# A change to a kernel

A Trainium2 kernel in Tile for eight cores. Each change is traced through the code before it is run; then its result is given, and at the end why.

## The inputs

From the reference program:

~~~python
kernel_name = 'mk_conv_attn_hybrid_d2_conv_nchw384_bd3b13'
~~~

The reference program's inputs, by name, type and shape, before any split over the cores:

~~~text
x: bfloat16 [8, 384, 32, 32]
L0_conv_norm_w: bfloat16 [384]
L0_conv_in_proj_w: bfloat16 [768, 384]
L0_conv_conv1d_w: bfloat16 [384, 4]
L0_conv_conv1d_b: bfloat16 [384]
L0_conv_x_proj_w: bfloat16 [56, 384]
L0_conv_dt_proj_w: bfloat16 [384, 24]
L0_conv_dt_proj_b: bfloat16 [384]
L0_conv_A_log: bfloat16 [384, 16]
L0_conv_D_param: bfloat16 [384]
L0_conv_out_proj_w: bfloat16 [384, 384]
L0_conv_scale_mod: bfloat16 [1]
L0_conv_dw_w: bfloat16 [384, 3, 3]
L0_conv_dw_b: bfloat16 [384]
L0_conv_res_scale: bfloat16 [1]
L1_attn_Wq: bfloat16 [384, 384]
L1_attn_bq: bfloat16 [384]
L1_attn_Wk: bfloat16 [384, 384]
L1_attn_bk: bfloat16 [384]
L1_attn_Wv: bfloat16 [384, 384]
L1_attn_bv: bfloat16 [384]
L1_attn_Wo: bfloat16 [384, 384]
L1_attn_bo: bfloat16 [384]
L1_ffn_c_fc_1: bfloat16 [1536, 32]
L1_ffn_c_fc_2: bfloat16 [1, 12]
L1_ffn_c_proj_1: bfloat16 [32, 1536]
L1_ffn_c_proj_2: bfloat16 [12, 1]
~~~

## The kernel

This version passes the check below. Parts that the changes do not touch are left out, as marked.

~~~python
from contextlib import ExitStack
import concourse.bass as bass
from concourse import mybir
ACT = mybir.ActivationFunctionType
ALU = mybir.AluOpType
AX = mybir.AxisListType
ET = mybir.EngineType
BF = mybir.dt.bfloat16
F32 = mybir.dt.float32
PSUM = bass.MemoryType.PSUM
C, T, N, R, H = 384, 1024, 16, 24, 6
J = 3
CHUNKS = [(0, 512), (512, 256), (768, 256)]
POSTS = [(0, 256), (256, 256), (512, 256), (768, 128), (896, 128)]
PB = (2, 2, 2)
P0 = "L0_conv_"
EXPLN = "natural_log_exp_and_others"
def input_shard_spec():
    return {"x": (("core_a", "core_b", "hbm"), None, None, None)}
def rev(ap):
    return ap[:, ::-1]
def pipe(items, stages, deep, mark=None):
    n, k = len(items), len(stages)
    held = [None] * n
    if deep:
        for step in range(n + k - 1):
            for s in range(k - 1, -1, -1):
                i = step - s
                if 0 <= i < n:
                    held[i] = stages[s](items[i], held[i])
            yield mark
        return
    for i in range(n):
        held[i] = stages[0](items[i], None)
        if k > 2 and i:
            stages[2](items[i - 1], held[i - 1])
        yield mark
        held[i] = stages[1](items[i], held[i])
        yield
    if k > 2:
        stages[2](items[-1], held[-1])
        yield
class Plan:
    def __init__(self):
        self.clk = {k: 0.0 for k in "VAGP"}
        self.rd = {}
        self.acc = {}
        self.slot = {}
        self.fill = None
        self.m = 0.0
    def reset(self):
        self.__init__()
    def alloc(self, tile, ring, bufs):
        name = tile[:].tensor.name
        ring.append(name)
        self.slot[name] = self.acc.get(ring[-1 - bufs], 0.0) if len(ring) > bufs else 0.0
        return tile
    def cost(self, key, nm, out, ins, n):
        if key == "P":
            return n * 0.53
        if key == "A":
            return n * 0.86 + 70
        if key == "G":
            return n * 2.03 + 60
        if nm == "tensor_tensor_scan":
            return n * 2.13 + 40
        slow = any(a.space == PSUM or a.dtype == F32 for a in [out] + ins)
        return n * (1.05 if slow else 0.56) + 60
    def keep_busy(self, start, a):
        t = max(self.rd.get(v.tensor.name, 0.0) for v in a[1:3])
        if start:
            t = max(t, self.slot.get(a[0].tensor.name, 0.0))
        while t - self.clk["P"] > 150:
            self.fill()
            self.clk["P"] += 80
    def note(self, key, nm, a, k):
        aps = [v for v in list(a) + list(k.values()) if hasattr(v, "tensor") and hasattr(v, "free_size")]
        if not aps or nm == "dma_start":
            self.clk[key] += 60
            return
        out = k["out"] if "out" in k else aps[0]
        ins = [v for v in aps if v is not out]
        n = max(v.free_size() for v in aps) if nm == "reduce_max" else out.free_size()
        t = self.clk[key]
        for v in ins:
            t = max(t, self.rd.get(v.tensor.name, 0.0))
        if key == "P" and k.get("start"):
            t = max(t, self.slot.pop(out.tensor.name, 0.0))
        f = t + self.cost(key, nm, out, ins, n)
        self.clk[key] = f
        self.rd[out.tensor.name] = f + (180 if key == "P" else 120)
        for v in aps:
            self.acc[v.tensor.name] = f + 100
        self.m = max(self.m, f + 150)
class Eng:
    def __init__(self, e, key, plan):
        self.e, self.key, self.plan = e, key, plan
    def __getattr__(self, nm):
        f = getattr(self.e, nm)
        def g(*a, **k):
            if self.key == "P" and self.plan.fill is not None:
                self.plan.keep_busy(k.get("start"), a)
            r = f(*a, **k)
            self.plan.note(self.key, nm, a, k)
            return r
        return g
def kernel(tc, ins, outs):
    nc = tc.nc
    plan = Plan()
    V, A, G, PE = (Eng(e, k, plan) for e, k in ((nc.vector, "V"), (nc.scalar, "A"), (nc.gpsimd, "G"), (nc.tensor, "P")))
    SP = nc.sync
    out = outs[0]
    X = {k: v[tuple(slice(None) for _ in v.shape)] for k, v in ins.items()}
    es, es_bw, es_pro, es_main = ExitStack(), ExitStack(), ExitStack(), ExitStack()
    pool = lambda st, name, bufs=1, **k: st.enter_context(tc.tile_pool(name=name, bufs=bufs, **k))
    con = pool(es, "con")
    dram = pool(es, "dram", 1, space=bass.MemoryType.DRAM)
    bw = pool(es_bw, "bw", 1, side="right")
    main = pool(es_main, "main")
    pro = pool(es_pro, "pro")
    es_ps = ExitStack()
    px = pool(es_ps, "px", 2, space=PSUM, reuse_waits="tile")
    pyp = pool(es_ps, "py", 1, space=PSUM, reuse_waits="tile")
    pm1 = pool(es_ps, "pm1", 2, space=PSUM, reuse_waits="tile")
    where = {k: pro for k in ("win", "xpw", "dtw", "sq")}
    where["dg1"] = main
    where.update({k: bw for k in ("wo_m", "pj1", "fc1", "dww", "dwd", "xpad", "uf", "ub", "dl1", "duT1", "c1d", "upad",
                                  "winT", "xpT", "dtT", "rstd", "rstb", "c1w", "alog", "Dd", "f2", "p2", "hsb", "nwC",
                                  "dtr", "crow", "du")})
    def T_(shape, dt, name):
        return where.get(name, con).tile(shape, dt, name=name)
    H2 = [slice(0, 512), slice(512, 1024)]
    x_sb = T_([128, J, T], BF, "x_sb")
    xin = X["x"][0].rearrange("c h w -> c (h w)").rearrange("(j p) t -> p j t", p=128)
    win = T_([128, 6, C], BF, "win")
    wr = X[P0 + "in_proj_w"].rearrange("(m p) c -> p m c", p=128)
    SP.dma_start(out=win[:, :3, :], in_=wr[:, :3, :])
    A.dma_start(out=x_sb[:, :, H2[1]], in_=xin[:, :, H2[1]])
    def col(name, key, w=1, eng=SP):
        t = T_([128, J, w], BF, name)
        src = X[key]
        if len(src.shape) == 1:
            a = src.rearrange("(j p o) -> p j o", p=128, o=1)
        elif len(src.shape) == 2:
            a = src.rearrange("(j p) k -> p j k", p=128)
        else:
            a = src.rearrange("(j p) a b -> p j (a b)", p=128)
        eng.dma_start(out=t[:], in_=a)
        return t
    normw = col("normw", P0 + "norm_w", 1, G)
    c1w = col("c1w", P0 + "conv1d_w", 4, A)
    c1b = col("c1b", P0 + "conv1d_b", 1, G)
    xpw = T_([56, C], BF, "xpw")
    SP.dma_start(out=xpw[:], in_=X[P0 + "x_proj_w"])
    dtw = col("dtw", P0 + "dt_proj_w", R, A)
    dtb = col("dtb", P0 + "dt_proj_b", 1, SP)
    alog = col("alog", P0 + "A_log", N, A)
    SP.dma_start(out=x_sb[:, :, H2[0]], in_=xin[:, :, H2[0]])
    SP.dma_start(out=win[:, 3:, :], in_=wr[:, 3:, :])
    Dp = col("Dp", P0 + "D_param")
    dww = col("dww", P0 + "dw_w", 9)
    dwb = col("dwb", P0 + "dw_b")
    sc2 = T_([128, 2], BF, "sc2")
    SP.dma_start(out=sc2[:, 0:1], in_=X[P0 + "scale_mod"].rearrange("(a b) -> a b", a=1).broadcast_to([128, 1]))
    SP.dma_start(out=sc2[:, 1:2], in_=X[P0 + "res_scale"].rearrange("(a b) -> a b", a=1).broadcast_to([128, 1]))
    f2 = T_([128, 12], BF, "f2")
    p2 = T_([128, 12], BF, "p2")
    late = {}
    def late_loads():
        late["wo_m"] = col("wo_m", P0 + "out_proj_w", C)
        fc1 = late["fc1"] = T_([128, 12, 32], BF, "fc1")
        SP.dma_start(out=fc1[:], in_=X["L1_ffn_c_fc_1"].rearrange("(m p) i -> p m i", p=128))
        pj1 = late["pj1"] = T_([32, 1536], BF, "pj1")
        SP.dma_start(out=pj1[:], in_=X["L1_ffn_c_proj_1"])
        SP.dma_start(out=f2[:], in_=X["L1_ffn_c_fc_2"].broadcast_to([128, 12]))
        SP.dma_start(out=p2[:], in_=X["L1_ffn_c_proj_2"].rearrange("a b -> b a").broadcast_to([128, 12]))
        for k in ("bq", "bk", "bv", "bo"):
            late[k] = col(k, "L1_attn_" + k)
    Wq, Wk, Wv, Wo = (T_([128, J, C], BF, k) for k in ("Wq", "Wk", "Wv", "Wo"))
    def big_loads():
        for t_, k in ((Wq, "Wq"), (Wk, "Wk"), (Wv, "Wv"), (Wo, "Wo")):
            SP.dma_start(out=t_[:], in_=X["L1_attn_" + k].rearrange("(j p) k -> p j k", p=128))
# ... lines 183 to 185 left out
    eps6 = T_([128, 1], F32, "eps6")
    nwC, c1b_f, dtb_f, dwb_f, bo_f, bk_f, bq_f, hb = (T_([128, J, 1], F32, n) for n in (
        "nwC", "c1b_f", "dtb_f", "dwb_f", "bo_f", "bk_f", "bq_f", "hb"))
    negA = T_([128, J, N], F32, "negA")
    c1d = T_([128, J, 4, 128], BF, "c1d")
    Dd = T_([128, J, 1, 128], BF, "Dd")
    dwd = T_([128, J, 9, 128], BF, "dwd")
    rsd = T_([128, J, 128], BF, "rsd")
    upad = T_([128, J, T + 6], BF, "upad")
    xpad = T_([128, J, 34, 34], BF, "xpad")
    sz = T_([128, J, T], BF, "sz")
    uf = T_([128, J, T], BF, "uf")
    ub = T_([128, J, T], BF, "ub")
    dl = [T_([128, J, T], F32, "dl%d" % d) for d in range(2)]
    duT = [T_([128, 8, C], BF, "duT%d" % d) for d in range(2)]
    Bt = [T_([128, 8, N], F32, "Bt%d" % d) for d in range(2)]
    cdram = [dram.tile([N, T], BF, name="cdram%d" % d) for d in range(2)]
    winT = T_([128, J, 2 * C], BF, "winT")
    xpT = T_([128, J, 56], BF, "xpT")
    dtT = T_([R, C], BF, "dtT")
    rstd = T_([128, 512], F32, "rstd")
    rstb = T_([128, T], BF, "rstb")
    ybs = T_([128, J, T], BF, "ybs")
    woT = T_([128, J, C], BF, "woT")
    RT = T_([128, 2, C], BF, "RT")
# ... lines 211 to 217 left out
    hsb = T_([128, N], BF, "hsb")
# ... lines 219 to 224 left out
    xn = lambda j, hf: xpad[:, j, 1 + hf * 16:17 + hf * 16, 1:33]
    def mkdiag(dst, src, w):
        G.affine_select(out=dst, in_=src[:, :, None].broadcast_to([128, w, 128]),
                        pattern=[[0, w], [-1, 128]], base=0, channel_multiplier=1,
                        compare_op=ALU.is_equal, fill=0.0)
    turn1 = [0]
    def pm(dt=F32, w=512, both=False):
        turn1[0] += 1
        if both and turn1[0] % 2:
            t_ = px.tile([128, 1024], F32, name="xp", tag="xp")
            return t_[:, :w] if dt == F32 else t_[:].bitcast(BF)[:, :w]
        return pm1.tile([128, w], dt, name="pm", tag="pm")
    def in_proj(m, hf, b=False):
        ps = pm(both=b)
        for j in range(J):
            PE.matmul(ps[:, :512], winT[:, j, m * 128:(m + 1) * 128], x_sb[:, j, H2[hf]],
                      start=(j == 0), stop=(j == J - 1))
        return ps
    def in_ev(m, hf, ps):
        V.tensor_tensor(upad[:, m, 3 + hf * 512:515 + hf * 512], ps[:, :512], rstd[:], ALU.mult)
    def ms(hf):
        V.tensor_tensor(sq, x_sb[:, :, H2[hf]], x_sb[:, :, H2[hf]], ALU.mult)
        ss = pm()
        for j in range(J):
            PE.matmul(ss[:], ones[:], sq[:, j, :], start=(j == 0), stop=(j == J - 1))
        A.activation(rstd[:], ss[:], ACT.Ln, bias=eps6[:], scale=1.0 / C)
        A.activation(rstd[:], rstd[:], ACT.Exp, scale=-0.5)
    def conv(d, m, hf, b=False):
        ps = pm(both=b)
        for k in range(4):
            o = hf * 512 + (k if d == 0 else 6 - k)
            PE.matmul(ps[:, :512], c1d[:, m, k, :], upad[:, m, o:o + 512], start=(k == 0), stop=(k == 3))
        return ps
    def xproj(u, hf):
        ps = pm()
        for j in range(J):
            PE.matmul(ps[:56, :], xpT[:, j, :], u[:, j, H2[hf]], start=(j == 0), stop=(j == J - 1))
        return ps
    def xp_ev(d, hf, ps, e1, e2):
        e1(dtr[:, H2[hf]], ps[32:56, :])
        e2(crow[:, H2[hf]], ps[:16, :])
        SP.dma_start(out=cdram[d][:, H2[hf]], in_=crow[:, H2[hf]])
    def bproj(u, hf):
        ps = pm()
        for c in range(4):
            for j in range(J):
                o = hf * 512 + c * 128
                PE.matmul(ps[:, c * N:(c + 1) * N], u[:, j, o:o + 128], xpT[:, j, 16:32],
                          start=(j == 0), stop=(j == J - 1))
        return ps
    def b_ev(d, hf, ps, e):
        e(Bt[d][:, hf * 4:hf * 4 + 4, :].rearrange("p c n -> p (c n)"), ps[:, :4 * N])
    def dtproj(j, hf, b=False):
        ps = pm(both=b)
        PE.matmul(ps[:, :512], dtT[:, j * 128:(j + 1) * 128], dtr[:, H2[hf]], start=True, stop=True)
        return ps
    def du_tr(d, u, j, hf, eng, cp):
        du = bw.tile([128, 512], BF, name="du", tag="du", bufs=2)
        eng.tensor_tensor(du[:], dl[d][:, j, H2[hf]], u[:, j, H2[hf]], ALU.mult)
        yield
        tp = pm(BF, 1024)
        for c in range(4):
            PE.transpose(tp[:, c * 128:(c + 1) * 128], du[:, c * 128:(c + 1) * 128], ident[:])
        yield
        cp(duT[d][:, hf * 4:hf * 4 + 4, j * 128:(j + 1) * 128], tp[:, :512].rearrange("p (c e) -> p c e", c=4))
        yield
    LOOKB = 3
    gmb = [False]
    t_py = [None]
# ... lines 294 to 299 left out
    G.affine_select(out=ident[:], in_=ident[:], pattern=[[-1, 128]], base=0, channel_multiplier=1,
                    compare_op=ALU.is_equal, fill=0.0)
# ... lines 302 to 311 left out
    for j in range(J):
# ... lines 313 to 317 left out
        else:
            (A.activation(winT[:, j, :C], tp[:, :C], ACT.Copy, scale=nwC[:, j, :]) if j == 1 else
             V.tensor_scalar(winT[:, j, :C], tp[:, :C], nwC[:, j, :], None, ALU.mult))
    ms(1)
    pss = [in_proj(m, 1, True) for m in range(J)]
# ... lines 323 to 327 left out
    tq = tp[:, :C].rearrange("p (j e) -> p j e", j=J)
    A.copy(xpT[:, :, 0:16], tq[:, :, 40:56])
    A.copy(xpT[:, :, 16:32], tq[:, :, 24:40])
    A.copy(xpT[:, :, 32:56], tq[:, :, 0:24])
    V.tensor_copy(dtb_f[:], dtb[:])
    tp = pm(BF, 1024, True)
    for j in range(J):
        PE.transpose(tp[:R, j * 128:(j + 1) * 128], dtw[:, j, :], ident[:])
    V.tensor_copy(dtT[:], tp[:R, :C])
    for m in range(J):
        ps = conv(1, m, 1, True)
        A.activation(ub[:, m, H2[1]], ps[:, :512], ACT.Silu, bias=c1b_f[:, m, :])
    xp_ev(1, 1, xproj(ub, 1), V.tensor_copy, A.copy)
    bps = bproj(ub, 1)
    for j in range(J):
        ps = dtproj(j, 1, True)
        A.activation(dl[1][:, j, H2[1]], ps[:, :512], ACT.Softplus, bias=dtb_f[:, j, :])
        if j == 0:
            b_ev(1, 1, bps, V.tensor_copy)
            for _ in du_tr(1, ub, 0, 1, V, V.tensor_copy):
                pass
    A.preload_act_table_set(EXPLN)
    A.activation(negA[:], alog[:], ACT.Exp)
    V.tensor_scalar(negA[:], negA[:], -1.0, None, ALU.mult)
    def dg_block(nb, hf):
        for c in range(hf * 4, hf * 4 + 4):
            mkdiag(dg1[:, c, nb * 4:nb * 4 + 4, :], Bt[1][:, c, nb * 4:nb * 4 + 4], 4)
    dg_block(0, 1)
    es_pro_open = [True]
    dAp = hp = cbp = None
    class Tb:
        def __init__(s, j, n, t0, L):
            s.j, s.n, s.t0, s.L = j, n, t0, L
            s.ts = slice(t0, t0 + L)
        def feedA(s):
            s.dA = dAp.tile([128, s.L], F32, name="dA", tag="dA")
            A.activation(s.dA[:], dl[1][:, s.j, s.ts], ACT.Exp, scale=negA[:, s.j, s.n:s.n + 1])
        def feedC(s):
            s.cb = cbp.tile([128, s.L], BF, name="cb", tag="cb")
            SP.dma_start(out=s.cb[:], in_=cdram[1][s.n:s.n + 1, s.ts].broadcast_to([128, s.L]))
        def feedP(s):
            s.xp = px.tile([128, 1024], F32, name="xp", tag="xp")
            for c in range(s.L // 128):
                PE.matmul(s.xp[:, c * 128:(c + 1) * 128], duT[1][:, s.t0 // 128 + c, s.j * 128:(s.j + 1) * 128],
                          dg1[:, s.t0 // 128 + c, s.n, :], start=True, stop=True)
        def scan(s):
            s.h = hp.tile([128, s.L], BF, name="h", tag="h")
            init = hsb[:, s.n:s.n + 1] if s.j == 0 and s.t0 == 0 else 0.0
            V.tensor_tensor_scan(rev(s.h[:]), rev(s.dA[:]), rev(s.xp[:, :s.L]), init, ALU.mult, ALU.add)
        def ymul(s, eng):
            s.pr = hp.tile([128, s.L], BF, name="pr", tag="pr")
            eng.tensor_tensor(s.pr[:], s.h[:], s.cb[:], ALU.mult)
            if s.j == 0 and s.t0:
                A.copy(hsb[:, s.n:s.n + 1], s.h[:, 0:1])
        def yred(s):
            if s.n == 0 and s.t0 + s.L == T:
                t_py[0] = pyp.tile([128, T], F32, name="py", tag="py")
            py = t_py[0]
            for o in range(0, s.L, 512):
                PE.matmul(py[:, s.t0 + o:s.t0 + o + 512], ident[:], s.pr[:, o:o + 512], start=s.n == 0, stop=False)
            if s.n == N - 1 and s.t0 == 0:
                for q in H2:
                    PE.matmul(py[:, q], Dd[:, s.j, 0, :], ub[:, s.j, q], start=False, stop=False)
                    PE.matmul(py[:, q], Dd[:, s.j, 0, :], uf[:, s.j, q], start=False, stop=True)
                A.copy(ybs[:, s.j, :], py[:])
    def bg_lo():
        V.tensor_copy(rstb[:, H2[1]], rstd[:])
        ms(0)
        yield
        V.tensor_copy(rstb[:, H2[0]], rstd[:])
        for m in range(J):
            ps = in_proj(m, 0)
            yield
            in_ev(m, 0, ps)
            if m == 0:
                dg_block(1, 1)
        for m in range(J):
            ps = conv(1, m, 0)
            yield
            A.activation(ub[:, m, H2[0]], ps[:], ACT.Identity, bias=c1b_f[:, m, :])
        dg_block(2, 1)
        yield
        gmb[0] = True
        A.activation(ub[:, :, H2[0]], ub[:, :, H2[0]], ACT.Silu)
        A.preload_act_table_set(EXPLN)
        gmb[0] = False
        yield
        ps = xproj(ub, 0)
        pb = bproj(ub, 0)
        yield
        xp_ev(1, 0, ps, A.copy, A.copy)
        b_ev(1, 0, pb, A.copy)
        yield
        for j in range(J):
            ps = dtproj(j, 0)
            yield
            A.activation(dl[1][:, j, H2[0]], ps[:], ACT.Identity, bias=dtb_f[:, j, :])
        dg_block(3, 1)
        yield
        gmb[0] = True
        A.activation(dl[1][:, :, H2[0]], dl[1][:, :, H2[0]], ACT.Softplus)
        A.preload_act_table_set(EXPLN)
        gmb[0] = False
        yield
        dg_block(0, 0)
        yield from du_tr(1, ub, 0, 0, V, A.copy)
        mark["lo"] = True
        for nb in range(1, 4):
            dg_block(nb, 0)
            yield
            yield
        late_loads()
        for j in (1, 2):
            for hf in (1, 0):
                yield from du_tr(1, ub, j, hf, V, A.copy)
            mark[j] = True
    def bg_rest():
        tz = bw.tile([128, J, 128], BF, name="tz")
        for m in range(J, 2 * J):
            tp = pm(BF, 1024)
            for j in range(J):
                PE.transpose(tp[:, j * 128:(j + 1) * 128], win2[:, m - J, j * 128:(j + 1) * 128], ident[:])
            yield
            for j in range(J):
                A.activation(winT[:, j, m * 128:(m + 1) * 128], tp[:, j * 128:(j + 1) * 128], ACT.Copy,
                             scale=nwC[:, j, :])
        for j in range(J):
            mkdiag(Dd[:, j, :, :], Dp[:, j, :], 1)
        V.tensor_tensor(dww[:], dww[:], nwC[:].broadcast_to([128, J, 9]), ALU.mult)
        for j in range(J):
            for hf in range(2):
                V.tensor_tensor(xn(j, hf), x32(x_sb[:, j, H2[hf]]), x32(rstb[:, H2[hf]]), ALU.mult)
            yield
            mkdiag(dwd[:, j], dww[:, j, :], 9)
        V.tensor_scalar(hb[:], dwb[:], 0.5, None, ALU.mult)
        for m in range(J):
            for hf in range(2):
                ps = pm()
                for j in range(J):
                    PE.matmul(x32(ps[:]), winT[:, j, C + m * 128:C + (m + 1) * 128], xn(j, hf),
                              start=(j == 0), stop=(j == J - 1))
                yield
                A.copy(sz[:, m, H2[hf]], ps[:])
                ps = conv(0, m, hf)
                yield
                A.activation(uf[:, m, H2[hf]], ps[:], ACT.Identity, bias=c1b_f[:, m, :])
        yield
        gmb[0] = True
        A.activation(uf[:], uf[:], ACT.Silu)
        A.preload_act_table_set(EXPLN)
        gmb[0] = False
        mark["uf"] = True
        yield
        yield
        yield
        gmb[0] = True
        A.activation(sz[:], sz[:], ACT.Silu)
        A.preload_act_table_set(EXPLN)
        gmb[0] = False
        yield
        for j in range(J):
            for hf in range(2):
                ps = pm()
                for kk in range(9):
                    dy, dx = kk // 3, kk % 3
                    PE.matmul(x32(ps[:]), dwd[:, j, kk, :],
                              xpad[:, j, hf * 16 + dy:hf * 16 + dy + 16, dx:dx + 32],
                              start=(kk == 0), stop=(kk == 8))
                    if kk == 4:
                        yield
                yield
                A.activation(th[:, j, H2[hf]], ps[:], ACT.Identity, bias=hb[:, j, :], scale=0.5)
        G.tensor_tensor(cs[:], sc2[:, 0:1], sc2[:, 1:2], ALU.mult)
        r2 = bw.tile([128, J, 1], F32, name="r2")
        V.tensor_scalar(r2[:], nwC[:], sc2[:, 1:2], 0.5, ALU.mult, ALU.mult)
        for j in range(J):
            V.tensor_scalar(rsd[:, j, :], ident[:], r2[:, j, :], None, ALU.mult)
        yield
        gmb[0] = True
        A.activation(th, th, ACT.Tanh)
        A.preload_act_table_set(EXPLN)
        gmb[0] = False
        yield
        yield
        for j in range(J):
            for hf in range(2):
                s = H2[hf]
                V.tensor_tensor(x32(th[:, j, s]), x32(th[:, j, s]), xn(j, hf), ALU.mult)
                yield
                ps = pm()
                PE.matmul(ps[:], rsd[:, j, :], th[:, j, s], start=True, stop=False)
                PE.matmul(x32(ps[:]), rsd[:, j, :], xn(j, hf), start=False, stop=False)
                PE.matmul(ps[:], ident[:], x_sb[:, j, s], start=False, stop=True)
                yield
                A.copy(x_sb[:, j, s], ps[:])
        for hf in range(2):
            ps = xproj(uf, hf)
            pb = bproj(uf, hf)
            yield
            xp_ev(0, hf, ps, A.copy, A.copy)
            b_ev(0, hf, pb, A.copy)
        yield
        for j in range(J):
            for hf in range(2):
                ps = dtproj(j, hf)
                yield
                A.activation(dl[0][:, j, H2[hf]], ps[:], ACT.Identity, bias=dtb_f[:, j, :])
        yield
        gmb[0] = True
        A.activation(dl[0][:], dl[0][:], ACT.Softplus)
        A.preload_act_table_set(EXPLN)
        gmb[0] = False
        yield
        for j in range(J):
            for hf in range(2):
                yield from du_tr(0, uf, j, hf, V, A.copy)
        big_loads()
        wo_m, fc1, pj1 = late["wo_m"], late["fc1"], late["pj1"]
        for a, n in ((late["bo"], bo_f), (late["bk"], bk_f)):
            V.tensor_copy(n[:], a[:])
        V.tensor_scalar(bq_f[:], late["bq"][:], 0.125, None, ALU.mult)
        for m_, sg_ in ((mts, 1), (mst, -1)):
# ... lines 550 to 552 left out
        yield
        for k, src in enumerate((f2, p2)):
            A.copy(RT[:, k, :].rearrange("p (a b) -> p a b", b=12), src[:, None, :].broadcast_to([128, 32, 12]))
            G.affine_select(out=RT[:, k, :], in_=RT[:, k, :], pattern=[[1, C]], base=0, channel_multiplier=-12,
# ... lines 557 to 560 left out
        for j in range(J):
            tp = pm(BF, 1024)
            for o in range(J):
                PE.transpose(tp[:, o * 128:(o + 1) * 128], wo_m[:, o, j * 128:(j + 1) * 128], ident[:])
            yield
            A.activation(woT[:, j, :], tp[:, :C], ACT.Copy, scale=cs[:])
# ... lines 567 to 574 left out
        for q in range(2):
            tp = pm(BF, 1024)
            for m in range(6):
                PE.transpose(tp[:32, m * 128:(m + 1) * 128], fc1[:, q * 6 + m, :], ident[:])
            yield
            A.copy(fcT[:32, q * 768:(q + 1) * 768], tp[:32, :768])
        tp = pm(BF, 1024)
        for m in range(12):
            PE.transpose(tp[:, m * 32:(m + 1) * 32], pj1[:, m * 128:(m + 1) * 128], ident[:32, :32])
        yield
        A.copy(pjT[:, :, :32], tp[:, :384].rearrange("p (m i) -> p m i", m=12))
        pb = pm()
        for m in range(J):
            for j in range(J):
                PE.matmul(pb[:, m:m + 1], Wo[:, j, m * 128:(m + 1) * 128], late["bv"][:, j, :],
                          start=(j == 0), stop=(j == J - 1))
        yield
        V.tensor_tensor(bo2[:].rearrange("p j o -> p (j o)"), pb[:, :J],
                        bo_f[:].rearrange("p j o -> p (j o)"), ALU.add)
    mark = {}
    win2 = bw.tile([128, J, C], BF, name="win2")
    G.tensor_copy(win2[:], win[:, 3:, :]) if False else SP.dma_start(out=win2[:], in_=wr[:, 3:, :])
    es_pro.close()
    dAp = pool(es_main, "dAp", LOOKB + 1)
    hp = pool(es_main, "hp", 3)
    cbp = pool(es_main, "cbp", 5)
    def bg_all():
        yield from bg_lo()
        yield from bg_rest()
    bg = bg_all()
    tb = [Tb(0, n, 512, 512) for n in range(N)] + [Tb(0, n, 0, 512) for n in range(N)]
    tb += [Tb(j, n, 0, T) for j in (1, 2) for n in range(N)]
    nb_ = len(tb)
    def need(k):
        t = tb[k]
        while (t.j == 0 and t.t0 == 0 and "lo" not in mark) or (t.j and t.j not in mark):
            if next(bg, "end") == "end":
                break
    nA = nC = 0
    for i in range(-1, nb_ + 2):
        while nA < nb_ and nA <= i + (1 if gmb[0] else LOOKB):
            need(nA)
            tb[nA].feedA()
            nA += 1
        while nC < nb_ and nC <= i + 2:
            tb[nC].feedC()
            nC += 1
        if i + 1 < nb_:
            tb[i + 1].feedP()
        if 0 <= i < nb_:
            tb[i].scan()
        if 1 <= i <= nb_:
            tb[i - 1].ymul(V if (i - 1) % (2 if i <= 16 else 5) == 1 else G)
        if i >= 2:
            if tb[i - 2].n == N - 1 and tb[i - 2].t0 == 0:
                while "uf" not in mark:
                    next(bg)
            tb[i - 2].yred()
        if 0 <= i < nb_:
            for _ in range(PB[0] if i < 16 else PB[1] if i < 32 else PB[2]):
                if next(bg, "end") == "end":
                    mark.setdefault("end", i)
    print("BG end", mark.get("end"), nb_)
    for _ in bg:
        pass
    es_sched.close()
    es_ps.close()
    es_main.close()
    es_bw.close()
    es_sc = ExitStack()
    wk = pool(es, "wk", 1, reuse_waits="tile")
    banks = {}
    for k, n_ in (("a", 1), ("s", 1), ("x", 1), ("r", 1)):
        banks[k] = [(pool(es, "pm_" + k, 1, space=PSUM, reuse_waits="tile"), "pm_" + k, 1)]
    px = pool(es_sc, "px2", 3, space=PSUM, reuse_waits="tile")
    pyp = pool(es_sc, "py2", 1, space=PSUM, reuse_waits="tile")
    rings, turn = {}, {}
    def pm(k="s", dt=F32, w=512):
        turn[k] = turn.get(k, -1) + 1
        p, tag, n_ = banks[k][turn[k] % len(banks[k])]
        return plan.alloc(p.tile([128, w], dt, name=tag, tag=tag), rings.setdefault(tag, []), n_)
    def deep(k):
        return len(banks[k]) > 1
    def W_(shape, dt, name, bufs=1):
        return wk.tile(shape, dt, name=name, tag=name, bufs=bufs)
    hst = W_([128, J, N], BF, "hst")
    vx = W_([128, 8, H, 65], BF, "vx")
    qz = W_([97, H, T], BF, "qz")
    ctx = W_([128, J, T], BF, "ctx")
    gt = ybs
    kz = W_([97, H, T], BF, "kz")
    mb_ = [W_([128, 8], BF, "mb%d" % i) for i in range(2)]
    class Stream:
        def __init__(s, name, gen):
            s.name, s.gen, s.fin, s.blocked, s.last = name, gen, 0.0, False, None
        def pull(s):
            plan.m = 0.0
            r = next(s.gen, "end")
            s.fin = max(s.fin, plan.m)
            s.last = "sync" if r == "sync" else None
            return r
    streams = []
    SLACK = {None: 1500, "sync": 200}
    def unblock(t):
        for o in streams:
            if o.blocked:
                o.blocked, o.fin = False, max(o.fin, t)
    def step():
        c = [s for s in streams if not s.blocked and (not gm[0] or s.name == "P")]
        if not fin[0]:
            v = plan.clk["V"]
            if plan.clk["A"] - 2500 > v or plan.clk["P"] - 1500 > v:
                return False
            c = [s for s in c if s.fin - SLACK[s.last] <= v]
        if not c:
            return False
        s = min(c, key=lambda s: s.fin + (1000 if s.name == "P" else 0))
        r = s.pull()
        if r == "wait":
            s.blocked = True
            return True
        if r == "end":
            streams.remove(s)
        unblock(s.fin)
        return True
    fin, gm, now, pend = [False], [False], [0], []
    def evac(dst, src, scale=None, bias=None):
        n_ = dst.free_size()
        if plan.clk["V"] + n_ * 1.05 + (60 if fin[0] else 3000) < plan.clk["A"] + n_ * 0.86 + 70:
            if bias is None and scale is None:
                V.tensor_copy(dst, src)
            elif bias is None:
                V.tensor_scalar(dst, src, scale, None, ALU.mult)
            elif scale is None:
                V.tensor_scalar(dst, src, bias, None, ALU.add)
            else:
                V.tensor_scalar(dst, src, scale, bias, ALU.mult, ALU.add)
            return
        if bias is None:
            A.activation(dst, src, ACT.Copy, scale=1.0 if scale is None else scale)
        else:
            A.activation(dst, src, ACT.Identity, bias=bias, scale=1.0 if scale is None else scale)
    def evac_r(dst, src, L, m, ts, bias=None):
        ps, plain = src
        if not plain:
            evac(dst, ps[:, :L], None, bias)
        elif bias is None:
            V.tensor_tensor(dst, ps[:, :L], x_sb[:, m, ts], ALU.add)
        else:
            V.scalar_tensor_tensor(dst, ps[:, :L], bias, x_sb[:, m, ts], ALU.add, ALU.add)
    def layernorm(src, L, res, kb, q):
        xc = W_([128, J, L], BF, "xc" + q)
        xh = W_([128, J, L], BF, "xh" + q)
        nm = W_([128, L], BF, "nm" + q)
        rs = W_([128, L], BF, "rs" + q)
        lv = W_([128, L], F32, "lv" + q)
        ps = pm(kb)
        for j in range(J):
            PE.matmul(ps[:, :L], ones[:], src[:, j, :], start=(j == 0), stop=(j == J - 1))
        yield
        A.activation(nm[:], ps[:, :L], ACT.Copy, scale=-1.0 / C)
        yield "sync"
        V.tensor_tensor(xc[:], src, nm[:, None, :].broadcast_to([128, J, L]), ALU.add)
        V.tensor_tensor(xh[:], xc[:], xc[:], ALU.mult)
        yield
# ... lines 740 to 752 left out
        ts = slice(t0, t0 + L)
        def mm(m, _):
            ps = pm("r")
            for j in range(J):
                PE.matmul(ps[:, :L], woT[:, j, m * 128:(m + 1) * 128], gt[:, j, ts], start=(j == 0),
                          stop=fin[0] and j == J - 1)
            if not fin[0]:
                PE.matmul(ps[:, :L], ident[:], x_sb[:, m, ts], start=False, stop=True)
            return ps, fin[0]
# ... lines 762 to 778 left out
        def pevac(it, ps):
            kind, m = it
            if kind == "v":
                evac(vx[:, t0 // 128 + m, :, :64], ps[:, :C].rearrange("p (h e) -> p h e", h=H))
                return
            for hh in range(2):
                p = slice(hh * 64, hh * 64 + 64)
                if kind == "k":
                    evac(kz[:64, 2 * m + hh, ts], ps[p, :L], None, bk_f[p, m, :])
                else:
                    evac(qz[:64, 2 * m + hh, ts], ps[p, :L], 0.125, bq_f[p, m, :])
        yield from pipe([("k", 0), ("q", 0), ("k", 1), ("q", 1), ("k", 2), ("q", 2)]
                        + [("v", c) for c in range(L // 128)], [proj, pevac], deep("r"))
    def maxi(b):
        S = 128 * b + 128
# ... lines 794 to 798 left out
        def sc(it, _):
            h, pc, s0, s1, lastp = it
            ps = pm("x")
            if lastp:
                PE.matmul(ps[:, s1 - s0 - 128:s1 - s0], ident[:], mts[:], start=True, stop=False,
                          skip_group_check=True)
            PE.matmul(ps[:, :s1 - s0], qz[:96, h, q_], kz[:96, h, s0:s1],
                      start=not lastp, stop=True, skip_group_check=True)
            return ps
        def rmax(it, ps):
            h, pc, s0, s1, lastp = it
            V.reduce_max(mx[:, h, pc:pc + 1], ps[:, :s1 - s0], axis=AX.X)
            if lastp and h == H - 1:
                if np_ == 2:
                    V.tensor_tensor(mx[:, :, 0], mx[:, :, 0], mx[:, :, 1], ALU.max)
                V.tensor_scalar(mb[:, :H], mx[:, :, 0], -1.0, None, ALU.mult)
# ... lines 815 to 827 left out
        def st(it, _):
            h, s0, s1 = it
            ps = pm()
            for sb in range(s0, s1):
                d_ = ps[:, (sb - s0) * 128:(sb - s0 + 1) * 128]
                dgl = sb == nsb - 1
                if dgl:
                    PE.matmul(d_, ident[:], mst[:], start=True, stop=False, skip_group_check=True)
                PE.matmul(d_, kz[:, h, sb * 128:(sb + 1) * 128], qz[:, h, q_],
                          start=not dgl, stop=True, skip_group_check=True)
            return ps
        def ex(it, ps):
            h, s0, s1 = it
            w = (s1 - s0) * 128
            pt = W_([128, 512], BF, "pt", 3)
            A.activation(pt[:, :w], ps[:, :w], ACT.Exp)
            return pt
        def pv(it, pt):
            h, s0, s1 = it
            if not hold:
                hold.append(pm("a"))
            for sb in range(s0, s1):
                PE.matmul(hold[0][:, h * 65:h * 65 + 65], pt[:, (sb - s0) * 128:(sb - s0 + 1) * 128], vx[:, sb, h, :],
                          start=(h == 0 and sb == 0), stop=(h == H - 1 and sb == nsb - 1), skip_group_check=True)
# ... lines 852 to 867 left out
    def post(t0, L, kp):
        ts = slice(t0, t0 + L)
        def wo(m, _):
            ps = pm(kp)
            for j in range(J):
                PE.matmul(ps[:, :L], Wo[:, j, m * 128:(m + 1) * 128], ctx[:, j, ts], start=(j == 0),
                          stop=fin[0] and j == J - 1)
            if not fin[0]:
                PE.matmul(ps[:, :L], ident[:], x_sb[:, m, ts], start=False, stop=True)
            return ps, fin[0]
# ... lines 878 to 891 left out
        def up(m):
            ps = pm(kp)
            for a in range(gp):
                PE.matmul(ps[:, a * L:(a + 1) * L], fcT[:, (gp * m + a) * 128:(gp * m + a + 1) * 128], xr[:],
                          start=True, stop=True)
            return ps
        n_ = 12 // gp
        gm[0] = True
        nb = 2 if deep(kp) else 1
# ... lines 901 to 920 left out
        def dn(m, _):
            ps = pm(kp)
            PE.matmul(ps[:, :L], RT[:, 1, m * 128:(m + 1) * 128], pr[:], start=True, stop=fin[0])
            if not fin[0]:
                PE.matmul(ps[:, :L], ident[:], x_sb[:, m, ts], start=False, stop=True)
            return ps, fin[0]
# ... lines 927 to 934 left out
        def stores():
            for q in range(8):
                SP.dma_start(out=out[q].rearrange("c h w -> c (h w)").rearrange("(j p) t -> p j t", p=128)[:, :, ts],
                             in_=every[:, q, :].rearrange("p (j t) -> p j t", j=J))
        if fin[0]:
            stores()
        else:
# ... lines 942 to 945 left out
    def s_R():
        yield from fills()
        for t0, L in CHUNKS:
            for o in range(0, L, 256):
                w = min(256, L - o)
                while st_["gt"] < (t0 + L) // 128 or lock[0] == "P":
                    yield "wait"
                lock[0] = "R"
# ... lines 954 to 956 left out
                yield
        if fin[0]:
            banks["p"].append(banks["r"].pop())
            idle = pm("r")
            plan.fill = lambda: nc.tensor.matmul(idle[:, :128], ident[:], ones[:], start=True, stop=True,
                                                 skip_group_check=True)
    def s_X():
        for b in range(8):
            while st_["r"] <= b:
                yield "wait"
            yield from maxi(b)
            st_["x"] = b + 1
            yield
    def s_S():
        for b in range(8):
            while st_["x"] <= b:
                yield "wait"
            yield from attn(b)
            st_["s"] = b + 1
            yield
    def s_P():
        for t0, L in POSTS:
            while st_["s"] < (t0 + L) // 128 or (not fin[0] and lock[0] == "R"):
                yield "wait"
            kp = "p" if fin[0] else "r"
            if kp == "r":
                lock[0] = "P"
            yield from post(t0, L, kp)
            if kp == "r":
                lock[0] = None
            yield
    dgs_ = {}
    LOOKA = 5
    def mkdg(ci):
        t0, L = CHUNKS[ci]
        dgs_[ci] = [W_([128, N, 128], BF, "dgf", 8) for _ in range(L // 128)]
        w = 4 if ci == 0 else N
        for n0 in range(0, N, w):
            for c in range(L // 128):
                mkdiag(dgs_[ci][c][:, n0:n0 + w, :], Bt[0][:, t0 // 128 + c, n0:n0 + w], w)
    class Grp:
        def __init__(s, ci, j, n0):
            s.ci, s.j, s.n0 = ci, j, n0
            s.t0, s.L = CHUNKS[ci]
            s.G = 512 // s.L
        def feedA(s):
            L, G_ = s.L, s.G
            s.cb = W_([128, G_, L], BF, "cb", 7)
            SP.dma_start(out=s.cb[:], in_=cdram[0][s.n0:s.n0 + G_, s.t0:s.t0 + L][None].broadcast_to([128, G_, L]))
            s.dA = W_([128, G_, L], F32, "dA", LOOKA + 1)
            for i in range(G_):
                A.activation(s.dA[:, i, :], dl[0][:, s.j, s.t0:s.t0 + L], ACT.Exp,
                             scale=negA[:, s.j, s.n0 + i:s.n0 + i + 1])
        def feedP(s):
            L, G_ = s.L, s.G
            s.xp = plan.alloc(px.tile([128, G_, L], F32, name="xp", tag="xp"), rings.setdefault("xp", []), 3)
            for i in range(G_):
                for c in range(L // 128):
                    PE.matmul(s.xp[:, i, c * 128:(c + 1) * 128],
                              duT[0][:, s.t0 // 128 + c, s.j * 128:(s.j + 1) * 128],
                              dgs_[s.ci][c][:, s.n0 + i, :], start=True, stop=True)
        def scan(s):
            s.h = W_([128, s.G, s.L], BF, "h", 4)
            for i in range(s.G):
                init = hst[:, s.j, s.n0 + i:s.n0 + i + 1] if s.ci else 0.0
                V.tensor_tensor_scan(s.h[:, i, :], s.dA[:, i, :], s.xp[:, i, :], init, ALU.mult, ALU.add)
        def ymul(s):
            s.pr = W_([128, s.G, s.L], BF, "pr", 3)
            (V if s.ci == 0 and s.n0 % 6 == 5 else G).tensor_tensor(s.pr[:], s.h[:], s.cb[:], ALU.mult)
            if s.ci + 1 < len(CHUNKS):
                A.copy(hst[:, s.j, s.n0:s.n0 + s.G], s.h[:, :, s.L - 1])
        def yred(s):
            L, ts = s.L, slice(s.t0, s.t0 + s.L)
            if s.n0 == 0:
                t_py[0] = pyp.tile([128, L], F32, name="py", tag="py")
                PE.matmul(t_py[0][:], ident[:], ybs[:, s.j, ts], start=True, stop=False)
            lastg = s.n0 + s.G == N
            for i in range(s.G):
                PE.matmul(t_py[0][:], ident[:], s.pr[:, i, :], start=False, stop=lastg and i == s.G - 1)
            if lastg:
                V.tensor_tensor(gt[:, s.j, ts], t_py[0][:], sz[:, s.j, ts], ALU.mult)
                if s.j == J - 1:
                    st_["gt"] = (s.t0 + L) // 128
                    unblock(plan.clk["V"])
    def fills():
        for h in range(H):
            A.activation(qz[64:96, h, :], x_sb[64:96, 0, :], ACT.Copy, scale=0.0)
            yield
            yield
        for h in range(H):
            A.activation(kz[64:96, h, :], x_sb[64:96, 0, :], ACT.Copy, scale=0.0)
            yield
            yield
            A.activation(kz[96:97, h, :], x_sb[96:97, 0, :], ACT.Copy, scale=0.0, bias=1.0)
            yield
            yield
    streams += [Stream(n_, g_()) for n_, g_ in (("R", s_R), ("X", s_X), ("S", s_S), ("P", s_P))]
    with tc.manual_schedule(engines={ET.PE, ET.DVE, ET.Activation, ET.Pool}):
        A.preload_act_table_set(EXPLN)
        mkdg(0)
        V.memset(vx[:, :, :, 64:65], 1.0)
        groups = [Grp(ci, j, n0) for ci in range(len(CHUNKS)) for j in range(J)
                  for n0 in range(0, N, 512 // CHUNKS[ci][1])]
        plan.reset()
        LOOK, LAG = 2, 2
        nextA = 0
        ng = len(groups)
        seen = {}
        for i in range(-LOOK, ng + LAG):
            while nextA < ng and nextA <= i + (1 if gm[0] else LOOKA):
                groups[nextA].feedA()
                nextA += 1
            if i + LOOK < ng:
                groups[i + LOOK].feedP()
            if 0 <= i < ng:
                g_ = groups[i]
                g_.scan()
                seen[g_.ci] = seen.get(g_.ci, 0) + 1
                if seen[g_.ci] == 8 and g_.ci + 1 < len(CHUNKS):
                    mkdg(g_.ci + 1)
            if 1 <= i <= ng:
                groups[i - 1].ymul()
            if LAG <= i:
                groups[i - LAG].yred()
            if 0 <= i < ng:
                now[0] = i
                while pend and pend[0][0] <= i:
                    pend.pop(0)[1]()
                while step():
                    pass
                if i + 1 == ng or groups[i + 1].ci != groups[i].ci:
                    print("PULLS", groups[i].ci, st_)
        for _, f in pend:
            f()
# ... lines 1091 to 1094 left out
    banks["p"] = [(pool(es_f, "pf_p", 1, space=PSUM, reuse_waits="tile"), "pf_p", 1)]
    fin[0] = True
    unblock(0.0)
    with tc.manual_schedule(engines={ET.PE, ET.DVE, ET.Activation, ET.Pool}):
        while step():
            pass
    assert not streams
    es_f.close()
    es.close()
~~~

## The check

Each version is built for the chip and then run in the instruction-level simulator with its race detector on. The run must end, and the outputs must be finite and agree with the reference within bounds. A version can fail by a data race, a semaphore race, a deadlock, NaN or inf, wrong values, a read of memory that it has not written, or a refusal by the build. The simulator fills memory that was never written with NaN and refuses most reads of bytes that still belong to an earlier tile. Tile gives a tile its slot at its first write; tiles of one tag take their slots in the order in which the code first writes them, while other ready work may be reordered; a deadlock over slots is found when the kernel is built.

## Change 1, to the kernel above

~~~diff
--- before.py
+++ after.py
@@ -12,7 +12,6 @@
 J = 3
 CHUNKS = [(0, 512), (512, 256), (768, 256)]
 POSTS = [(0, 256), (256, 256), (512, 256), (768, 128), (896, 128)]
-PB = (2, 2, 2)
 P0 = "L0_conv_"
 EXPLN = "natural_log_exp_and_others"
 def input_shard_spec():
@@ -47,6 +46,7 @@
         self.acc = {}
         self.slot = {}
         self.fill = None
+        self.col = 0.53
         self.m = 0.0
     def reset(self):
         self.__init__()
@@ -57,7 +57,7 @@
         return tile
     def cost(self, key, nm, out, ins, n):
         if key == "P":
-            return n * 0.53
+            return n * self.col
         if key == "A":
             return n * 0.86 + 70
         if key == "G":
@@ -124,8 +124,8 @@
     pm1 = pool(es_ps, "pm1", 2, space=PSUM, reuse_waits="tile")
     where = {k: pro for k in ("win", "xpw", "dtw", "sq")}
     where["dg1"] = main
-    where.update({k: bw for k in ("wo_m", "pj1", "fc1", "dww", "dwd", "xpad", "uf", "ub", "dl1", "duT1", "c1d", "upad",
-                                  "winT", "xpT", "dtT", "rstd", "rstb", "c1w", "alog", "Dd", "f2", "p2", "hsb", "nwC",
+    where.update({k: bw for k in ("wo_m", "pj1", "fc1", "dww", "dwd", "xpad", "ub", "dl1", "duT1", "c1d", "upad",
+                                  "winT", "xpT", "dtT", "rstd", "rstb", "c1w", "alog", "f2", "p2", "hsb", "nwC",
                                   "dtr", "crow", "du")})
     def T_(shape, dt, name):
         return where.get(name, con).tile(shape, dt, name=name)
@@ -387,17 +387,16 @@
                 PE.matmul(py[:, s.t0 + o:s.t0 + o + 512], ident[:], s.pr[:, o:o + 512], start=s.n == 0, stop=False)
             if s.n == N - 1 and s.t0 == 0:
                 for q in H2:
-                    PE.matmul(py[:, q], Dd[:, s.j, 0, :], ub[:, s.j, q], start=False, stop=False)
-                    PE.matmul(py[:, q], Dd[:, s.j, 0, :], uf[:, s.j, q], start=False, stop=True)
+                    PE.matmul(py[:, q], Dd[:, s.j, 0, :], ub[:, s.j, q], start=False, stop=True)
                 A.copy(ybs[:, s.j, :], py[:])
     def bg_lo():
         V.tensor_copy(rstb[:, H2[1]], rstd[:])
         ms(0)
-        yield
+        yield "sync"
         V.tensor_copy(rstb[:, H2[0]], rstd[:])
         for m in range(J):
             ps = in_proj(m, 0)
-            yield
+            yield "sync"
             in_ev(m, 0, ps)
             if m == 0:
                 dg_block(1, 1)
@@ -408,6 +407,7 @@
         dg_block(2, 1)
         yield
         gmb[0] = True
+        plan.clk["A"] += 2500
         A.activation(ub[:, :, H2[0]], ub[:, :, H2[0]], ACT.Silu)
         A.preload_act_table_set(EXPLN)
         gmb[0] = False
@@ -425,6 +425,7 @@
         dg_block(3, 1)
         yield
         gmb[0] = True
+        plan.clk["A"] += 2500
         A.activation(dl[1][:, :, H2[0]], dl[1][:, :, H2[0]], ACT.Softplus)
         A.preload_act_table_set(EXPLN)
         gmb[0] = False
@@ -436,6 +437,8 @@
             dg_block(nb, 0)
             yield
             yield
+        for j in range(J):
+            mkdiag(Dd[:, j, :, :], Dp[:, j, :], 1)
         late_loads()
         for j in (1, 2):
             for hf in (1, 0):
@@ -451,8 +454,6 @@
             for j in range(J):
                 A.activation(winT[:, j, m * 128:(m + 1) * 128], tp[:, j * 128:(j + 1) * 128], ACT.Copy,
                              scale=nwC[:, j, :])
-        for j in range(J):
-            mkdiag(Dd[:, j, :, :], Dp[:, j, :], 1)
         V.tensor_tensor(dww[:], dww[:], nwC[:].broadcast_to([128, J, 9]), ALU.mult)
         for j in range(J):
             for hf in range(2):
@@ -473,6 +474,7 @@
                 A.activation(uf[:, m, H2[hf]], ps[:], ACT.Identity, bias=c1b_f[:, m, :])
         yield
         gmb[0] = True
+        plan.clk["A"] += 2500
         A.activation(uf[:], uf[:], ACT.Silu)
         A.preload_act_table_set(EXPLN)
         gmb[0] = False
@@ -481,6 +483,7 @@
         yield
         yield
         gmb[0] = True
+        plan.clk["A"] += 2500
         A.activation(sz[:], sz[:], ACT.Silu)
         A.preload_act_table_set(EXPLN)
         gmb[0] = False
@@ -504,6 +507,7 @@
             V.tensor_scalar(rsd[:, j, :], ident[:], r2[:, j, :], None, ALU.mult)
         yield
         gmb[0] = True
+        plan.clk["A"] += 2500
         A.activation(th, th, ACT.Tanh)
         A.preload_act_table_set(EXPLN)
         gmb[0] = False
@@ -512,6 +516,8 @@
         for j in range(J):
             for hf in range(2):
                 s = H2[hf]
+                if j + hf == 0:
+                    yield "sync"
                 V.tensor_tensor(x32(th[:, j, s]), x32(th[:, j, s]), xn(j, hf), ALU.mult)
                 yield
                 ps = pm()
@@ -534,6 +540,7 @@
                 A.activation(dl[0][:, j, H2[hf]], ps[:], ACT.Identity, bias=dtb_f[:, j, :])
         yield
         gmb[0] = True
+        plan.clk["A"] += 2500
         A.activation(dl[0][:], dl[0][:], ACT.Softplus)
         A.preload_act_table_set(EXPLN)
         gmb[0] = False
@@ -588,7 +595,7 @@
             for j in range(J):
                 PE.matmul(pb[:, m:m + 1], Wo[:, j, m * 128:(m + 1) * 128], late["bv"][:, j, :],
                           start=(j == 0), stop=(j == J - 1))
-        yield
+        yield "sync"
         V.tensor_tensor(bo2[:].rearrange("p j o -> p (j o)"), pb[:, :J],
                         bo_f[:].rearrange("p j o -> p (j o)"), ALU.add)
     mark = {}
@@ -601,7 +608,19 @@
     def bg_all():
         yield from bg_lo()
         yield from bg_rest()
+    class Stream:
+        def __init__(s, name, gen):
+            s.name, s.gen, s.fin, s.blocked, s.last = name, gen, 0.0, False, None
+        def pull(s):
+            plan.m = 0.0
+            r = next(s.gen, "end")
+            s.fin = max(s.fin, plan.m)
+            s.last = "sync" if r == "sync" else None
+            return r
     bg = bg_all()
+    bgs = Stream("B", bg)
+    plan.reset()
+    plan.col = 0.7
     tb = [Tb(0, n, 512, 512) for n in range(N)] + [Tb(0, n, 0, 512) for n in range(N)]
     tb += [Tb(j, n, 0, T) for j in (1, 2) for n in range(N)]
     nb_ = len(tb)
@@ -624,17 +643,21 @@
         if 0 <= i < nb_:
             tb[i].scan()
         if 1 <= i <= nb_:
-            tb[i - 1].ymul(V if (i - 1) % (2 if i <= 16 else 5) == 1 else G)
+            t = tb[i - 1]
+            tg = max(plan.clk["G"], plan.rd.get(t.h[:].tensor.name, 0.0)) + 2.05 * t.L
+            t.ymul(V if tg > plan.clk["V"] + 0.9 * tb[min(i, nb_ - 1)].L else G)
         if i >= 2:
-            if tb[i - 2].n == N - 1 and tb[i - 2].t0 == 0:
-                while "uf" not in mark:
-                    next(bg)
             tb[i - 2].yred()
         if 0 <= i < nb_:
-            for _ in range(PB[0] if i < 16 else PB[1] if i < 32 else PB[2]):
-                if next(bg, "end") == "end":
-                    mark.setdefault("end", i)
-    print("BG end", mark.get("end"), nb_)
+            while "end" not in mark:
+                v, room = plan.clk["V"], 0.45 * tb[i].L
+                if max(bgs.fin - (50 if bgs.last else room), plan.clk["P"] - room, plan.clk["A"] - 1500,
+                       plan.clk["G"] - 2500) > v:
+                    break
+                if bgs.pull() == "end":
+                    mark["end"] = i
+    print("PULLS BG end", mark.get("end"), nb_)
+    plan.col = 0.53
     for _ in bg:
         pass
     es_sched.close()
@@ -664,15 +687,6 @@
     gt = ybs
     kz = W_([97, H, T], BF, "kz")
     mb_ = [W_([128, 8], BF, "mb%d" % i) for i in range(2)]
-    class Stream:
-        def __init__(s, name, gen):
-            s.name, s.gen, s.fin, s.blocked, s.last = name, gen, 0.0, False, None
-        def pull(s):
-            plan.m = 0.0
-            r = next(s.gen, "end")
-            s.fin = max(s.fin, plan.m)
-            s.last = "sync" if r == "sync" else None
-            return r
     streams = []
     SLACK = {None: 1500, "sync": 200}
     def unblock(t):
@@ -1001,7 +1015,7 @@
             s.G = 512 // s.L
         def feedA(s):
             L, G_ = s.L, s.G
-            s.cb = W_([128, G_, L], BF, "cb", 7)
+            s.cb = W_([128, G_, L], BF, "cb", 6)
             SP.dma_start(out=s.cb[:], in_=cdram[0][s.n0:s.n0 + G_, s.t0:s.t0 + L][None].broadcast_to([128, G_, L]))
             s.dA = W_([128, G_, L], F32, "dA", LOOKA + 1)
             for i in range(G_):
@@ -1030,6 +1044,7 @@
             if s.n0 == 0:
                 t_py[0] = pyp.tile([128, L], F32, name="py", tag="py")
                 PE.matmul(t_py[0][:], ident[:], ybs[:, s.j, ts], start=True, stop=False)
+                PE.matmul(t_py[0][:], Dd[:, s.j, 0, :], uf[:, s.j, ts], start=False, stop=False)
             lastg = s.n0 + s.G == N
             for i in range(s.G):
                 PE.matmul(t_py[0][:], ident[:], s.pr[:, i, :], start=False, stop=lastg and i == s.G - 1)
~~~

### Trace

1. The diff in order.
 - `PB` removed; `Plan.col` added, used in the P cost.
 - `uf` and `Dd` leave the `bw` list, so they live in `con`.
 - `Tb.yred` drops the `uf` matmul; the `ub` one gets `stop=True`.
 - `bg_lo` and `bg_rest`: some yields become `"sync"`, and `plan.clk["A"] += 2500` is added before table switches.
 - The `Dd` diagonals move from `bg_rest` to `bg_lo`, before `late_loads()`.
 - `Stream` moves up; `bgs` wraps `bg`; `plan.reset()` and `col = 0.7` follow.
 - The `ymul` engine is chosen by clocks, the `"uf" in mark` wait goes, and the fixed two pulls a step become a clock-gated loop.
 - Tag `cb` in the second phase goes from 7 to 6 buffers; `Grp.yred` gains a `Dd` × `uf` matmul.

2. Space. `uf` is 3·1024·2 = 6144 bytes per partition and `Dd` 3·128·2 = 768. In phase one they only change pools. In phase two they add 6912, less 1024 for the `cb` buffer. The total cannot be formed because several allocations are left out.

3. `Dd` before its first read. The first reader is `yred` of `tb[31]`, at i = 33. `need(32)` runs by i = 29, or by i = 31 with `gmb` set, and pulls until `1 in mark`. That mark follows the moved `mkdiag` loop, so the write precedes the read in code order.

4. `uf` in phase two. `for _ in bg: pass` drains the generator before `Grp.yred`, so `A.activation(uf[:], uf[:], ACT.Silu)` has been issued. `con` stays open until `es.close()`. Both operands are SBUF bf16 and the output is the open `py` bank. The added matmul has `start=False` behind the `ybs` matmul with `start=True`, and `stop` still comes on the last one. D·ub is in `ybs` and D·uf is added here, so the sum is preserved.

5. Which background writes did two pulls a step guarantee? The main loop also reads `dg1`. Before the loop only `dg_block(0, 1)` runs, giving n = 0..3 for c = 4..7. `feedP` of `tb[4]` reads `dg1[:, s.t0 // 128 + c, s.n, :]` with n = 4, c = 4..7. These come from `dg_block(1, 1)` in `bg_lo`. `need` does not guard them: its test is `t.t0 == 0 and "lo" not in mark` or `t.j`, and `tb[4]` has j = 0, t0 = 512.

6. Which pull issues `dg_block(1, 1)`? Pull 1 ends after `ms(0)`. Pull 2 does the `rstb` copy and `in_proj(0, 0)`, then yields. Pull 3 does `in_ev(0, 0, ps)` and `dg_block(1, 1)`. `feedP` of `tb[4]` runs at i = 3, ahead of that step's pulls, so three pulls are needed in steps 0, 1 and 2. The old code made six.

7. The gate at i = 0, all clocks starting from zero.
 - At i = -1 three Exps put A at 1530; `dA` of `tb[0]` is ready at 510 + 120 = 630. `feedP` puts P at 4·128·0.7 = 358.
 - At i = 0 A reaches 2041, P 717, and the scan costs 512·2.13 + 40 = 1130, so V = 630 + 1130 = 1760.
 - The gate is open: P − 230 and A − 1500 are below 1760, and `fin` is 0.
 - Pull 1: the F32 copy costs 598, V = 2358; the square of 1536 elements, taken as bf16, costs 920, V = 3278. Three matmuls from 3398 end at 4473, ready 4653. Ln ends 5163, Exp starts 5283 and ends 5793. `fin` = 5943, `last` = "sync".
 - The test `bgs.fin - 50` = 5893 > 3278 breaks the loop.

8. i = 1. `feedP` gives P = 4831. The scan of `tb[1]` has inputs ready at 1140 and 897, so V = 3278 + 1130 = 4408. `ymul` compares tg = 1880 + 1050 = 2930 with 4408 + 461, so G does it and V stays. 5893 > 4408, so no pull. The margin of about 1485 does not hang on the dtype of `sq`, since a slower square moves V and `fin` alike.

9. i = 2. `xp` of `tb[2]` is ready at 5011, so the scan ends at 6141. `ymul` goes to G again. `fin` − 50 = 5893, P − 230 = 5317 and A − 1500 = 5455 all lie below 6141, so pull 2 happens. Its copy puts V at 6739; `in_proj` ends P at 6622. `plan.m` is 6739 + 150 = 6889, and `last` is "sync". Could the loop pull again? The test is 6839 > 6739, so it breaks. This holds for any numbers: the pull's own V operation puts `fin` at least 150 past V's clock, and the slack is only 50.

10. i = 3. `feedA` and `feedC` come first, then `tb[4].feedP()`. Only two pulls were made, so no instruction has yet been issued that writes `dg1[:, 4:8, 4:8, :]`. Tile builds dependencies from accesses already traced; the later `affine_select` becomes a write after the read, so it waits for this matmul rather than feeding it. `dg1` is in `main`, opened while `pro` was not yet in use, and the visible code writes nothing else there. Its allocation and the initial code around it are partly left out, but `dg_block` is defined in printed lines and only called for block 0 beforehand. The matmul reads bytes that were never written.

11. Remaining places. `dg_block(2, 1)` comes at pull 8, needed by `tb[8]` at i = 7, and `dg_block(3, 1)` at pull 15, needed by i = 11: the same lack of a guard. After "lo", `dg_block(2, 0)` and `dg_block(3, 0)` depend on the gate alone too. The `ymul` choice only swaps V and G on SBUF operands, legal on both.

12. Weighing. The `Dd`/`uf` move keeps its sums and order. The pacing loop is certain, at build time, to issue `feedP` of `tb[4]` before `dg_block(1, 1)`, independent of hardware timing. The forecast is a read of unwritten `dg1` bytes.

Verdict before the run: it reads memory that it has not written, or goes out of bounds (chance of passing: 6 in 100).

### Result

The version read memory that it had not written, or went out of bounds.

~~~text
concourse.bass_interp.WorkerFailure: Worker process crashed during simulation: 1 (exit code 1), 2 (exit code 1), 3 (exit code 1), 4 (exit code 1), 5 (exit code 1), 6 (exit code 1), 7 (exit code 1), 8 (exit code 1)
Worker 1 raised RuntimeError: Attempt to read data for sbuf tensor dg1_198 (id: 68) accessed memory that's uninitialized
(The other workers' errors are in this exception's `raised`, and on stderr.)
~~~

## Trying a fix

Step 10 found it: the uninitialized `dg1_198` is `dg1`, whose columns n = 4..7, c = 4..7 `tb[4].feedP()` reads before `dg_block(1, 1)`. The clock gate dropped the guaranteed pulls. Each `feedP` must first pull its blocks; this also covers the places of step 11.

~~~diff
--- before.py
+++ after.py
@@ -350,5 +350,7 @@
     A.activation(negA[:], alog[:], ACT.Exp)
     V.tensor_scalar(negA[:], negA[:], -1.0, None, ALU.mult)
+    dg_done = set()
     def dg_block(nb, hf):
+        dg_done.add((nb, hf))
         for c in range(hf * 4, hf * 4 + 4):
             mkdiag(dg1[:, c, nb * 4:nb * 4 + 4, :], Bt[1][:, c, nb * 4:nb * 4 + 4], 4)
@@ -640,5 +642,8 @@
             nC += 1
         if i + 1 < nb_:
-            tb[i + 1].feedP()
+            t = tb[i + 1]
+            while any((t.n // 4, hf) not in dg_done for hf in range(t.t0 // 512, (t.t0 + t.L) // 512)):
+                bgs.pull()
+            t.feedP()
         if 0 <= i < nb_:
             tb[i].scan()
~~~

Every block that a `feedP` reads is now traced before its matmul: the pulls stop only when the block of n is recorded for each half read. All eight blocks come from the prologue and `bg_lo`, so the loop ends. No tile is added. The background work uses `pm1`, apart from the `px` slots of `feedP`, so no slot cycle is seen. The clocks still pace the rest. What remains is a fault in left-out lines or one that the crash hid. Chance of passing: 88 in 100.

The patched version passed the check.

The pass confirms that missing block writes were the fault. The patch cures it (not run on a chip): each `feedP` first pulls its blocks. It gives up only pacing: these pulls pass by the clock gate. The cause overstates one read: `tb[4].feedP()` uses `dg1[:, s.t0 // 128 + c, s.n, :]`, so n = 4 alone; 4..7 is what the block writes.

## Why change 1 failed

The rule comes from the code and the message: a writer must be issued before its reader, since Tile can only order a later write after an earlier read. Two pulls a step protected these lines before: pull 3 fell in step i = 1. By the code a chip would be harmed: it would multiply by whatever bytes lay there (not run).

The trace in hindsight. The forecast was right. Step 9 decided it: after pull 2 the gate compares 6839 with V at 6739, so pull 3 cannot come before i = 3; step 10 follows that to the read. The recount, including the `A.copy` into `hsb` behind the 5455 of step 9, agrees within rounding. The dtype of `sq` was assumed in step 7, and step 8 showed that the outcome does not hang on it. The result settles that bytes of `dg1` were unwritten when read, although some setup lines are left out; it does not say which bytes. The patched version leaves every `dg_block` call where it was and guards the places of step 11 as well. Its pass also bears out step 4 on the moved `Dd` and `uf` sum.

To carry over. When a fixed number of generator pulls per step becomes a clock-gated loop, list every buffer that the generator writes for the main loop, and check that something other than the pull rate puts each write before its first reader in code order.
